# Pacing of the per-tile indirect gathers on the GpSimd queue in a GNN segment-sum kernel

A Trainium2 kernel in raw Bass, reviewed for correctness before it was run.

## The reference

~~~python
import numpy as np
import jax
import jax.numpy as jnp
def _softmax(x, axis=-1):
    return jax.nn.softmax(x, axis=axis)
def _gelu(x):
    return jax.nn.gelu(x, approximate=True)
def _silu(x):
    return jax.nn.silu(x)
def _sigmoid(x):
    return jax.nn.sigmoid(x)
def _layernorm(x, axis=-1, eps=1e-05):
    m = jnp.mean(x, axis=axis, keepdims=True)
    v = jnp.var(x, axis=axis, keepdims=True)
    return (x - m) / jnp.sqrt(v + eps)
def _scatter_add(tgt, idx, src, axis=0):
    return tgt.at[idx].add(src)
def _segment_sum(src, seg, n):
    return jax.ops.segment_sum(src, seg, n)
kernel_name = 'mk_gnn_resnorm_d1_gnn_r8_f7e9a5'
def setup_inputs(seed: int=0):
    np.random.seed(seed)
    _w = jnp.asarray
    def _rec_inputs():
        import jax
        import jax.numpy as jnp
        _gk = jax.random.key(seed)
        x = -0.000202 + 1 * jax.random.normal(jax.random.fold_in(_gk, 1), (12500, 64), jnp.float32)
        src = jax.random.randint(jax.random.fold_in(_gk, 2), (400000,), 0, 12500, jnp.int32)
        dst = jax.random.randint(jax.random.fold_in(_gk, 3), (400000,), 0, 12500, jnp.int32)
        _o = jnp.argsort(dst, stable=True)
        src = src[_o]
        dst = dst[_o]
        edge_attr_64 = -8.16379e-05 + 0.999858 * jax.random.normal(jax.random.fold_in(_gk, 12), (400000, 64), jnp.float32)
        edge_weight1 = jax.random.uniform(jax.random.fold_in(_gk, 13), (400000, 1), jnp.float32, 0.0, 0.999999)
        return (x, src, dst, edge_attr_64, edge_weight1)
    x, src, dst, edge_attr_64, edge_weight1 = _rec_inputs()
    def _L0_gnn_setup():
        import jax, jax.numpy as jnp
        import numpy as np
        N_SRC = 12500
        N_DST = 12500
        N_EDGES = 200000
        HID = 64
        key = jax.random.key(seed)
        ks = jax.random.split(key, 7)
        feat_src = jax.random.normal(ks[0], (N_SRC, HID), dtype=jnp.float32)
        review_feat = jax.random.normal(ks[1], (N_EDGES, HID), dtype=jnp.float32)
        edge_w = jax.random.uniform(ks[2], (N_EDGES, 1), dtype=jnp.float32)
        bound = float(np.sqrt(6.0 / (HID + HID)))
        node_w = jax.random.uniform(ks[3], (HID, HID), dtype=jnp.float32, minval=-bound, maxval=bound)
        review_w = jax.random.uniform(ks[4], (HID, HID), dtype=jnp.float32, minval=-bound, maxval=bound)
        src_idx = jax.random.randint(ks[5], (N_EDGES,), 0, N_SRC, dtype=jnp.int32)
        dst_idx = jax.random.randint(ks[6], (N_EDGES,), 0, N_DST, dtype=jnp.int32)
        return {'feat_src': feat_src, 'review_feat': review_feat, 'edge_w': edge_w, 'node_w': node_w, 'review_w': review_w, 'src_idx': src_idx, 'dst_idx': dst_idx}
    _L0_gnn_all = _L0_gnn_setup()
    _L0_gnn_in = {k: v for k, v in _L0_gnn_all.items() if k in ('node_w', 'review_w')}
    del _L0_gnn_all
    return {'x': x, 'src': src, 'dst': dst, 'edge_attr_64': edge_attr_64, 'edge_weight1': edge_weight1, 'L0_gnn_node_w': _L0_gnn_in['node_w'], 'L0_gnn_review_w': _L0_gnn_in['review_w']}
def reference(x, src, dst, edge_attr_64, edge_weight1, L0_gnn_node_w, L0_gnn_review_w):
    import jax
    import jax.numpy as jnp
    def _L0_gnn_ref(feat_src, review_feat, edge_w, node_w, review_w, src_idx, dst_idx):
        import jax, jax.numpy as jnp
        import numpy as np
        N_SRC = 12500
        N_DST = 12500
        N_EDGES = 200000
        HID = 64
        h = feat_src @ node_w.T
        rf = review_feat @ review_w.T
        m = (h[src_idx] + rf) * edge_w
        return jax.ops.segment_sum(m, dst_idx, num_segments=N_DST)
    x = _layernorm(x + _L0_gnn_ref(x, edge_attr_64, edge_weight1, L0_gnn_node_w, L0_gnn_review_w, src, dst), axis=-1)
    return x
_drawn_inputs = setup_inputs
def setup_inputs(seed=0):
    import zlib
    import numpy as np
    out = dict(_drawn_inputs(seed))
    spreads = {}
    factors = {}
    for name, (base, spread) in spreads.items():
        noise = np.random.default_rng([zlib.crc32(name.encode()), seed]).standard_normal(out[name].shape)
        drawn = base * np.exp(spread * noise) if base else spread * noise
        out[name] = jnp.asarray(drawn.astype(out[name].dtype))
    for name, factor in factors.items():
        out[name] = (out[name] * factor).astype(out[name].dtype)
    return out
~~~

## The kernel before

This version passed the check below.

Parts that the change does not touch are left out, as marked.

~~~python
from contextlib import ExitStack
import concourse.bass as bass
from concourse import mybir
ALU = mybir.AluOpType
ACT = mybir.ActivationFunctionType
F32 = mybir.dt.float32
F16 = mybir.dt.float16
BF16 = mybir.dt.bfloat16
I32 = mybir.dt.int32
U32 = mybir.dt.uint32
AX_X = mybir.AxisListType.X
P = 128
LO_BITS = 7
TILES = 25
SLOTS = 4
PARTS = 5
PART_BUFS = 3
WIN = 128
WIN_SHIFT = 7
GT = 18
HOT_BUFS = 3
SPAN = 7
CHUNKS = 88
STEPS = (2, 1, 2, 1, 2)
LAST_STEPS = (2, 2, 2, 2, 2, 2)
LATE_CHUNKS = 2
LN_EPS = 1e-5
def build(nc, x, src, dst, attr, weight, node_w, review_w, out):
    NODES, F = x.shape
    EDGES = src.shape[0]
    CHUNK = P * TILES
    ALL_CHUNKS = EDGES // CHUNK
    GROUP = GT * P
    COUNTED_FROM = CHUNKS * CHUNK
    COUNTED = (EDGES - COUNTED_FROM) // P
    GROUPS = (COUNTED - 1) // GT + 1
    GT0 = COUNTED - (GROUPS - 1) * GT
    PER_PART = TILES // PARTS
    NS = GT * SPAN
    HI = (NODES - 1) // P + 1
    HALF = HI * SPAN // 2
    ROUND_CHUNKS, ROUND_GROUPS = sum(STEPS), len(STEPS)
    ROUNDS = (GROUPS - 1 - len(LAST_STEPS)) // ROUND_GROUPS
# ... lines 44 to 48 left out
    assert GT0 >= HOT_BUFS and GT % HOT_BUFS == 0
    assert TILES == PARTS * PER_PART and WIN == 1 << WIN_SHIFT and P == 1 << LO_BITS
    assert HI % 2 == 0 and HALF <= 512 and HI * SPAN <= 2048 and NS <= P and ALL_CHUNKS <= P
    MAX_WINDOWS = (NODES - 1) // WIN + 1
    ALL_WINDOWS = MAX_WINDOWS * ALL_CHUNKS
    late_rows = range(((CHUNKS - LATE_CHUNKS) * NODES // ALL_CHUNKS - WIN) // P,
                      (CHUNKS * NODES // ALL_CHUNKS + 2 * WIN) // P + 1)
    LATE_NODES = (late_rows[0] * P, (late_rows[-1] + 1) * P)
    J = 8
# ... lines 58 to 60 left out
    BLOCKS = len(blocks)
    late = [b for b, (h, _) in enumerate(blocks) if h in late_rows]
    early = [b for b in range(BLOCKS) if b not in late]
    ACT_BLOCKS = len(early) // 2 + 1
    assert late_rows[-1] + 1 < NODES // P and late_rows[0] > 0
    BY_P = NODES // P
    G_DST_DMAS = 1 + (GT - 1) // GT0 + 1
    with ExitStack() as ctx:
        def sb(name, shape, dt=F32):
            return ctx.enter_context(nc.sbuf_tensor(name, shape, dt))
        def ps(name, shape, dt=F32):
            return ctx.enter_context(nc.psum_tensor(name, shape, dt))
        def sem(name):
            return ctx.enter_context(nc.semaphore(name))
# ... lines 75 to 79 left out
        dst_left = sb("dst_left", [P, TILES])
        scatter = sb("scatter", [P, PART_BUFS, PER_PART, WIN])
        x_tab = sb("x_tab", [P, HI, F])
        counts = sb("counts", [P, HI, NS])
# ... lines 84 to 89 left out
        KEY, LO, W1, W2, REL, W0 = range(6)
        packed = sb("packed", [GT, W0, P])
        cols = sb("cols", [P, W0 + 1, GT])
        slot_rel = sb("slot_rel", [NS, 1])
        slot_no = sb("slot_no", [NS, 1])
        spread = sb("spread", [GT, NS])
        hot_key = [sb(f"hot_key{b}", [P, HI * SPAN], BF16) for b in range(HOT_BUFS)]
        hot_lo = [sb(f"hot_lo{b}", [P, 3, P], BF16) for b in range(HOT_BUFS)]
        hot_rel = sb("hot_rel", [P, GT, SPAN])
        x_sums = sb("x_sums", [P, NS])
        attr_sums = sb("attr_sums", [P, NS])
        fold = sb("fold", [P, F])
        slot_rows = sb("slot_rows", [NS, 2 * F])
        slot_scatter = sb("slot_scatter", [NS, WIN])
        column = sb("column", [P, WIN])
        count16 = sb("count16", [P, HI * SPAN], F16)
        ident = sb("ident", [P, P])
        eps = sb("eps", [P, 1])
        lo_all = sb("lo_all", [P, ALL_CHUNKS])
        base_tab = sb("base_tab", [1, ALL_CHUNKS], I32)
        window_tab = sb("window_tab", [1, ALL_CHUNKS + 1], I32)
        group_tab = sb("group_tab", [1, GROUPS], I32)
        flag_tab = sb("flag_tab", [1, 2], I32)
        room = counts[:, :, :].rearrange("p h n -> p (h n)")
        def part(at, np_, shape, dt=F32):
            size = 1
            for n in shape:
                size *= n
            flat = room[0:np_, at:at + size]
            flat = flat.bitcast(dt) if dt != F32 else flat
            return at + size, flat.rearrange("p (a b) -> p a b", a=shape[0])
        at, dst_i = part(0, ALL_CHUNKS, [1, CHUNK], I32)
        at, ones = part(at, P, [1, P])
        at, lo_diag = part(at, ALL_CHUNKS, [1, ALL_CHUNKS])
        at, lo_hi_col = part(at, ALL_CHUNKS, [1, 2])
        at, lo_hi_row = part(at, 1, [2, ALL_CHUNKS])
        at, windows_i = part(at, 1, [2, ALL_CHUNKS], I32)
        at, windows_f = part(at, 1, [2, ALL_CHUNKS])
        at, g_dst = part(at, GROUPS, [GT, P], I32)
        at, g_lo_hi = part(at, GROUPS, [2, GT])
        at, g_wide = part(at, GROUPS, [2, GT])
        at, g_bad = part(at, GROUPS, [1, 8])
        at, slot_far = part(at, NS, [2, GT])
        at, g_row = part(at, 1, [1, GROUPS])
        at, g_worst = part(at, 1, [1, 2])
        at, calm = part(at, 1, [4, LATE_CHUNKS])
        assert at <= HI * NS
        w_both = sb("w_both", [F, 2 * F])
        w_t = sb("w_t", [2 * F, 2 * F])
        w_mean = sb("w_mean", [2 * F, 1])
        x_total = sb("x_total", [P, HI])
        size = 2 * J * F
        square = room[:, 0:size].rearrange("p (b j f) -> p b j f", b=2, j=J)
        var, std, rstd = (room[:, size + n * HI:size + (n + 1) * HI] for n in range(3))
        window_ps = ps("window_ps", [P, 512])
        count_ps = [ps(f"count_ps{b}", [P, 2, 512]) for b in range(2)]
        x_sums_ps = ps("x_sums_ps", [P, 512])
        attr_ps = ps("attr_ps", [P, 512])
        turn_ps = ps("turn_ps", [P, 512])
        table_ps, row_ps, w_t_ps = count_ps[0][:, 0, :], count_ps[0][:, 1, :], count_ps[1][:, 1, :]
        out_ps = [count_ps[b][:, :, :].rearrange("p a (j f) -> p (a j) f", f=2 * F) for b in range(2)]
        slot_rows_ps = x_sums_ps[0:NS, P:P + 2 * F]
        slot_window_ps = turn_ps[:, 256:256 + WIN]
        REL_COL = (W0 + 1) * GT
        dst_loaded = sem("dst_loaded")
        g_dst_loaded = sem("g_dst_loaded")
        w_loaded = sem("w_loaded")
        x_tab_loaded = sem("x_tab_loaded")
        pool_made = sem("pool_made")
        consts_ready = sem("consts_ready")
        dve_step = sem("dve_step")
        col_ready = sem("col_ready")
        rows_turned = sem("rows_turned")
        tables_ready = sem("tables_ready")
        w_turned = sem("w_turned")
        w_t_ready = sem("w_t_ready")
        src_landed = [sem(f"src_landed{s}") for s in range(SLOTS)]
        edge_landed = [sem(f"edge_landed{s}") for s in range(SLOTS)]
        gathers_begun = sem("gathers_begun")
        gathered = [[sem(f"gathered{s}_{q}") for q in range(PARTS)] for s in range(SLOTS)]
        slot_free = [sem(f"slot_free{s}") for s in range(SLOTS)]
        scatter_ready = [sem(f"scatter_ready{q}") for q in range(PARTS)]
        part_used = [sem(f"part_used{q}") for q in range(PARTS - PART_BUFS)]
        window_summed = sem("window_summed")
        window_added = sem("window_added")
        left_ready = sem("left_ready")
        g_rows_landed = sem("g_rows_landed")
        g_attr_landed = sem("g_attr_landed")
        prepared = sem("prepared")
        prep_step = sem("prep_step")
        turned = sem("turned")
        cols_ready = sem("cols_ready")
        hot_rel_ready = sem("hot_rel_ready")
        hot_ready = sem("hot_ready")
        counted = sem("counted")
        counts_read = sem("counts_read")
        attr_read = sem("attr_read")
        x_summed = sem("x_summed")
        x_read = sem("x_read")
        slots_turned = sem("slots_turned")
        slots_read = sem("slots_read")
        slots_hot = sem("slots_hot")
        slots_multiplied = sem("slots_multiplied")
        slots_added = sem("slots_added")
        sums_ready = sem("sums_ready")
        out_multiplied = sem("out_multiplied")
        out_added = sem("out_added")
        totals_ready = sem("totals_ready")
        centred = sem("centred")
        squared = sem("squared")
        var_ready = sem("var_ready")
        std_ready = sem("std_ready")
        rstd_ready = sem("rstd_ready")
        act_scaled = sem("act_scaled")
        pool_scaled = sem("pool_scaled")
        stored = sem("stored")
        block = ctx.enter_context(nc.Block())
        def by_partition(dram, c):
            return dram[bass.ds(c * CHUNK, CHUNK)].rearrange("(p k) -> p k", k=TILES)
        def tiles_of(g):
            return GT0 if isinstance(g, int) and g == 0 else GT
        def edges_of(g):
            if isinstance(g, int) and g == 0:
                return bass.ds(COUNTED_FROM, GT0 * P)
            return bass.ds(COUNTED_FROM + GT0 * P + (g - 1) * GROUP, GROUP)
        def tiles_before(g):
            return 0 if isinstance(g, int) and g == 0 else (g - 1) * GT + GT0
        weights = weight.rearrange("e a -> (e a)")
        def is_narrow(eng):
            return eng.value_load(flag_tab[0:1, 0:1], min_val=0, max_val=1)
        def is_calm(eng):
            return eng.value_load(flag_tab[0:1, 1:2], min_val=0, max_val=1)
        def at_slot(c):
            return c, c % SLOTS, c // SLOTS
        def round_steps(r):
            i = 0
            for n, size in enumerate(STEPS):
                chunks = [(r * ROUND_CHUNKS + k, k % SLOTS, r * (ROUND_CHUNKS // SLOTS) + k // SLOTS)
                          for k in range(i, i + size)]
                yield r * ROUND_GROUPS + n + 1, chunks
                i += size
        def each_chunk(eng, first, until, do):
            rounds = range(-(-first // SLOTS), until // SLOTS)
            for c in range(first, rounds[0] * SLOTS):
                do(*at_slot(c))
            with eng.Fori(rounds[0], rounds[-1] + 1) as r:
                for s in range(SLOTS):
                    do(r * SLOTS + s, s, r)
            for c in range((rounds[-1] + 1) * SLOTS, until):
                do(*at_slot(c))
        @block.sync
        def _(sp):
            def load_src(c, s):
                sp.dma_start(src_sb[s][:, :], by_partition(src, c)).then_inc(src_landed[s], 16)
            def load_rest(c, s):
                sp.dma_start(dst_sb[s][:, :], by_partition(dst, c)).then_inc(edge_landed[s], 16)
                sp.dma_start(w_sb[s][:, :], by_partition(weights, c)).then_inc(edge_landed[s], 16)
                sp.dma_start(rows[:, s, :, F:2 * F],
                             attr[bass.ds(c * CHUNK, CHUNK), :].rearrange("(p k) f -> p k f", k=TILES)
                             ).then_inc(edge_landed[s], 16)
            def load_chunk(c, s, r):
                sp.wait_ge(slot_free[s], r + 1)
                load_src(c, s)
                load_rest(c, s)
            for s in range(SLOTS):
                load_src(s, s)
            sp.dma_start(dst_i[:, 0, :], dst.rearrange("(c e) -> c e", e=CHUNK)).then_inc(dst_loaded, 16)
            sp.dma_start(g_dst[1:GROUPS, :, :], dst[COUNTED_FROM + GT0 * P:EDGES].rearrange(
                "(g t e) -> g t e", t=GT, e=P)).then_inc(g_dst_loaded, 16)
            for t0 in range(0, GT, GT0):
                n = min(GT0, GT - t0)
                sp.dma_start(g_dst[0:1, t0:t0 + n, :], dst[COUNTED_FROM:COUNTED_FROM + n * P].rearrange(
                    "(a t e) -> a t e", a=1, e=P)).then_inc(g_dst_loaded, 16)
            sp.dma_start(w_both[:, 0:F], node_w).then_inc(w_loaded, 16)
            sp.dma_start(w_both[:, F:2 * F], review_w).then_inc(w_loaded, 16)
            for s in range(SLOTS):
                load_rest(s, s)
            each_chunk(sp, SLOTS, CHUNKS, load_chunk)
            sp.wait_ge(tables_ready, 1)
            with sp.If(is_narrow(sp) == 0):
                each_chunk(sp, CHUNKS, ALL_CHUNKS, load_chunk)
            for n, b in enumerate(early + late):
                h0, j = blocks[b]
                if n < ACT_BLOCKS:
                    sp.wait_ge(act_scaled, n + 1)
                else:
                    sp.wait_ge(pool_scaled, n - ACT_BLOCKS + 1)
                whole = min(j, BY_P - h0)
                sp.dma_start(out[h0 * P:(h0 + whole) * P, :].rearrange("(h l) f -> l h f", l=P),
                             x_tab[:, h0:h0 + whole, :]).then_inc(stored, 16)
                if whole < j:
                    sp.dma_start(out[BY_P * P:NODES, :], x_tab[0:NODES - BY_P * P, BY_P, :]).then_inc(stored, 16)
            sp.wait_ge(stored, 16 * (BLOCKS + (BY_P < HI)))
        @block.gpsimd
        def _(pool):
            def gather_chunk(c, s, r):
                pool.wait_ge(src_landed[s], (r + 1) * 16)
                pool.wait_ge(slot_free[s], r + 1)
                pool.sem_inc(gathers_begun, 1)
                for k in range(TILES):
                    pool.indirect_dma_start(
                        out=rows[:, s, k, 0:F], out_offset=None, in_=x,
                        in_offset=bass.IndirectOffsetOnAxis(ap=src_sb[s][:, k:k + 1].bitcast(U32), axis=0),
                    ).then_inc(gathered[s][k // PER_PART], 16)
            pool.memset(ident[:, :], 0.0).then_inc(pool_made, 1)
            pool.memset(spread[:, :], 1.0).then_inc(pool_made, 1)
            pool.memset(fold[:, :], 0.0).then_inc(pool_made, 1)
            pool.iota(count16[:, :], pattern=[[1, HI * SPAN]], base=0, channel_multiplier=0,
                      allow_small_or_imprecise_dtypes=True).then_inc(pool_made, 1)
            pool.iota(column[:, :], pattern=[[1, WIN]], base=0, channel_multiplier=0,
                      allow_small_or_imprecise_dtypes=True).then_inc(pool_made, 1)
            pool.iota(slot_far[:, 0, :], pattern=[[-SPAN, GT]], base=0, channel_multiplier=1,
                      allow_small_or_imprecise_dtypes=True).then_inc(pool_made, 1)
            pool.wait_ge(pool_made, 6)
            pool.affine_select(out=ident[:, :], in_=ident[:, :], compare_op=ALU.not_equal, fill=1.0,
                               base=0, pattern=[[-1, P]], channel_multiplier=1).then_inc(pool_made, 1)
            pool.affine_select(out=fold[:, :], in_=fold[:, :], compare_op=ALU.not_equal, fill=1.0,
                               base=0, pattern=[[-1, F]], channel_multiplier=1).then_inc(pool_made, 1)
            pool.affine_select(out=spread[:, :], in_=spread[:, :], compare_op=ALU.is_ge, fill=0.0,
                               base=0, pattern=[[1, NS]], channel_multiplier=-SPAN).then_inc(pool_made, 1)
            pool.wait_ge(pool_made, 9)
            pool.affine_select(out=fold[:, :], in_=fold[:, :], compare_op=ALU.not_equal, fill=1.0,
                               base=-F, pattern=[[-1, F]], channel_multiplier=1).then_inc(pool_made, 1)
            pool.affine_select(out=spread[:, :], in_=spread[:, :], compare_op=ALU.is_ge, fill=0.0,
                               base=SPAN - 1, pattern=[[-1, NS]], channel_multiplier=SPAN).then_inc(pool_made, 1)
            each_chunk(pool, 0, CHUNKS, gather_chunk)
            pool.wait_ge(tables_ready, 1)
            with pool.If(is_narrow(pool) == 0):
                each_chunk(pool, CHUNKS, ALL_CHUNKS, gather_chunk)
            for n, b in enumerate((early + late)[ACT_BLOCKS:]):
                h0, j = blocks[b]
                y = x_tab[:, h0:h0 + j, :]
                pool.wait_ge(rstd_ready, ACT_BLOCKS + n + 1)
                pool.tensor_tensor(y, y, rstd[:, h0:h0 + j].unsqueeze(2).to_broadcast([P, j, F]), ALU.mult
                                   ).then_inc(pool_scaled, 1)
        @block.vector
        def _(dve):
            steps = 0
            def step(ins):
                nonlocal steps
                steps += 1
                ins.then_inc(dve_step, 1)
                dve.wait_ge(dve_step, steps)
            def add_chunk(c, s, r, first=None):
                base = dve.value_load(base_tab[0:1, bass.ds(c, 1)], min_val=0, max_val=NODES - 1)
                if first is None:
                    first = dve.value_load(window_tab[0:1, bass.ds(c, 1)], min_val=0, max_val=ALL_WINDOWS)
                until = dve.value_load(window_tab[0:1, bass.ds(c + 1, 1)], min_val=0, max_val=ALL_WINDOWS)
                dve.wait_ge(edge_landed[s], (r + 1) * 48)
                dve.wait_ge(left_ready, first + c + 1)
                dve.tensor_scalar(dst_left[:, :], dst_sb[s][:, :], lo_all[:, bass.ds(c, 1)], None, ALU.subtract
                                  ).then_inc(left_ready, 1)
                with dve.Fori(first, until) as w:
                    dve.wait_ge(left_ready, w + c + 2)
                    for q in range(PARTS):
                        if q >= PART_BUFS:
                            dve.wait_ge(part_used[q - PART_BUFS], w + 1)
                        for i in range(PER_PART):
                            k = q * PER_PART + i
                            made = dve.tensor_scalar(scatter[:, q % PART_BUFS, i, :], column[:, :],
                                                     dst_left[:, k:k + 1], w_sb[s][:, k:k + 1],
                                                     ALU.is_equal, ALU.mult)
                        made.then_inc(scatter_ready[q], 1)
                    dve.wait_ge(window_summed, w + 1)
                    dve.wait_ge(window_added, w + 1)
                    dve.tensor_scalar(dst_left[:, :], dst_left[:, :], float(WIN), None, ALU.subtract
                                      ).then_inc(left_ready, 1)
                    to = nc.s_assert_within(
                        base + (w - first) * WIN, 0, NODES - 1, skip_runtime_bounds_check_because=
                        "a chunk's last window begins at or before its largest dst, which is a node")
                    dve.tensor_tensor(sums[:, bass.ds(to, WIN)], sums[:, bass.ds(to, WIN)],
                                      window_ps[:, 0:WIN], ALU.add).then_inc(window_added, 1)
                dve.sem_inc(slot_free[s], 1)
                return until
            def prepare(g):
                nt = tiles_of(g)
                dve.wait_ge(g_rows_landed, (g + 1) * 48)
                if not (isinstance(g, int) and g == 0):
                    dve.wait_ge(turned, g)
                src_i, dst_i, w_i = g_idx[0:nt, 0, :], g_idx[0:nt, 1, :], g_w[0:nt, :]
                cut, pack, parts = w_cut[0:nt, :, :], packed[0:nt, :, :], hi_lo[0:nt, :, :]
                dve.tensor_reduce(tile_first[0:nt, :], dst_i, AX_X, ALU.min).then_inc(prep_step, 1)
                dve.tensor_scalar(parts[:, 0, :], src_i, LO_BITS, None, ALU.arith_shift_right)
                dve.tensor_scalar(parts[:, 1, :], src_i, P - 1, None, ALU.bitwise_and)
                dve.tensor_copy(cut[:, 0, :], w_i).then_inc(prep_step, 1)
                dve.wait_ge(prep_step, 5 * g + 2)
                dve.tensor_scalar(pack[:, REL, :], dst_i, tile_first[0:nt, 0:1], None, ALU.subtract)
                dve.tensor_tensor(pack[:, W1, :], w_i, cut[:, 0, :], ALU.subtract).then_inc(prep_step, 1)
                dve.wait_ge(prep_step, 5 * g + 3)
                dve.tensor_copy(cut[:, 1, :], pack[:, W1, :]).then_inc(prep_step, 1)
                dve.scalar_tensor_tensor(pack[:, KEY, :], parts[:, 0, :], float(SPAN), pack[:, REL, :],
                                         ALU.mult, ALU.add)
                dve.tensor_copy(pack[:, LO, :], parts[:, 1, :]).then_inc(prep_step, 1)
                dve.wait_ge(prep_step, 5 * g + 5)
                dve.tensor_tensor(pack[:, W2, :], pack[:, W1, :], cut[:, 1, :], ALU.subtract
                                  ).then_inc(prepared, 1)
            def make_hot(g, tiles):
                n0 = tiles_before(g)
                for t in tiles:
                    h = t % HOT_BUFS
                    if t >= HOT_BUFS:
                        dve.wait_ge(counted, n0 + t - HOT_BUFS + 1)
                    dve.tensor_scalar(hot_key[h][:, :], count16[:, :], cols[:, KEY, t:t + 1], None, ALU.is_equal)
                    for i, part in enumerate((W0, W1, W2)):
                        made = dve.tensor_scalar(hot_lo[h][:, i, :], count16[:, 0:P], cols[:, LO, t:t + 1],
                                                 cols[:, part, t:t + 1], ALU.is_equal, ALU.mult)
                    made.then_inc(hot_ready, 1)
            def begin_hot(g):
                dve.wait_ge(cols_ready, g + 1)
                n0, nt = tiles_before(g), tiles_of(g)
                if not (isinstance(g, int) and g == 0):
                    dve.wait_ge(counted, n0)
                rel = hot_rel[:, 0:nt, :]
                dve.tensor_tensor(rel, column[:, 0:SPAN].unsqueeze(1).to_broadcast([P, nt, SPAN]),
                                  cols[:, REL, 0:nt].unsqueeze(2).to_broadcast([P, nt, SPAN]), ALU.is_equal
                                  ).then_inc(hot_rel_ready, 1)
                dve.wait_ge(hot_rel_ready, g * 2 + 1)
                dve.tensor_tensor(rel, rel, cols[:, W0, 0:nt].unsqueeze(2).to_broadcast([P, nt, SPAN]), ALU.mult
                                  ).then_inc(hot_rel_ready, 1)
                make_hot(g, range(HOT_BUFS))
            def make_slots_hot(g):
                dve.wait_ge(cols_ready, g + 1)
                dve.tensor_scalar(slot_scatter[:, :], column[0:NS, :], slot_rel[:, 0:1], None, ALU.is_equal
                                  ).then_inc(slots_hot, 1)
            def add_slots(g, until):
                base = dve.value_load(group_tab[0:1, bass.ds(g, 1)], min_val=0, max_val=NODES - 1)
                dve.wait_ge(window_added, until + 1)
                dve.wait_ge(slots_multiplied, g + 1)
                dve.tensor_tensor(sums[:, bass.ds(base, WIN)], sums[:, bass.ds(base, WIN)],
                                  slot_window_ps, ALU.add).then_inc(slots_added, 1)
                dve.wait_ge(slots_added, g + 1)
            def total_nodes():
                dve.wait_ge(x_tab_loaded, 32 if NODES % P else 16)
                for h0, j in blocks:
                    made = dve.tensor_reduce(x_total[:, h0:h0 + j], x_tab[:, h0:h0 + j, :], AX_X, ALU.add)
                made.then_inc(totals_ready, 1)
                dve.wait_ge(totals_ready, 1)
            def centre(b):
                h0, j = blocks[b]
                y = x_tab[:, h0:h0 + j, :]
                dve.scalar_tensor_tensor(y, x_total[:, h0:h0 + j].unsqueeze(2).to_broadcast([P, j, F]), -1.0 / F, y,
                                         ALU.mult, ALU.add).then_inc(centred, 1)
            def finish(which, before):
                centre(which[0])
                for n in range(len(which) + 2):
                    if n < len(which):
                        h0, j = blocks[which[n]]
                        y = x_tab[:, h0:h0 + j, :]
                        dve.wait_ge(centred, before + n + 1)
                        dve.wait_ge(out_multiplied, before + n + 1)
                        dve.tensor_tensor(y, y, out_ps[(before + n) % 2][:, 0:j, 0:F], ALU.add).then_inc(out_added, 1)
                    if n + 1 < len(which):
                        centre(which[n + 1])
                    if 1 <= n <= len(which):
                        h0, j = blocks[which[n - 1]]
                        dve.wait_ge(squared, before + n)
                        dve.tensor_reduce(var[:, h0:h0 + j], square[:, (before + n - 1) % 2, 0:j, :], AX_X, ALU.add
                                          ).then_inc(var_ready, 1)
                    if n >= 2:
                        h0, j = blocks[which[n - 2]]
                        dve.wait_ge(std_ready, before + n - 1)
                        dve.reciprocal(rstd[:, h0:h0 + j], std[:, h0:h0 + j]).then_inc(rstd_ready, 1)
            def sums_are_ready(until):
                dve.wait_ge(window_added, until + 1)
                dve.sem_inc(sums_ready, 1)
            for s in range(SLOTS):
                dve.sem_inc(slot_free[s], 1)
            dve.memset(ones, 1.0)
            dve.memset(eps[:, :], LN_EPS)
            dve.memset(x_sums[:, :], 0.0)
            dve.memset(attr_sums[:, :], 0.0)
            dve.memset(slot_rel[:, :], -1.0)
            dve.memset(x_tab[:, HI - 1, :], 0.0).then_inc(consts_ready, 1)
            dve.memset(sums[:, :], 0.0).then_inc(window_added, 1)
            dve.wait_ge(pool_made, 11)
            step(dve.tensor_scalar(slot_far[:, 1, :], slot_far[:, 0, :], 0.0, float(P), ALU.is_lt, ALU.mult))
            step(dve.scalar_tensor_tensor(slot_far[:, 1, :], slot_far[:, 1, :], float(P), slot_far[:, 0, :],
                                          ALU.mult, ALU.add))
            dve.tensor_reduce(slot_no[:, :], slot_far[:, 1, :], AX_X, ALU.min)
            dve.tensor_scalar(spread[0:1, :], spread[0:1, :], 1.0, None, ALU.subtract)
            dve.wait_ge(dst_loaded, 16)
            dve.tensor_reduce(lo_hi_col[:, 0, 1:2], dst_i[:, 0, :], AX_X, ALU.max)
            step(dve.tensor_reduce(lo_hi_col[:, 0, 0:1], dst_i[:, 0, :], AX_X, ALU.min))
            dve.tensor_scalar(lo_diag[:, 0, :], ident[0:ALL_CHUNKS, 0:ALL_CHUNKS], lo_hi_col[:, 0, 0:1], None, ALU.mult)
            dve.wait_ge(g_dst_loaded, G_DST_DMAS * 16)
            dve.tensor_reduce(g_lo_hi[:, 0, :], g_dst, AX_X, ALU.min)
            step(dve.tensor_reduce(g_lo_hi[:, 1, :], g_dst, AX_X, ALU.max))
            dve.tensor_tensor(g_wide[:, 0, :], g_lo_hi[:, 1, :], g_lo_hi[:, 0, :], ALU.subtract)
            step(dve.tensor_scalar(g_wide[:, 1, :], g_lo_hi[:, 0, :], g_lo_hi[:, 0, 0:1], None, ALU.subtract))
            dve.tensor_reduce(g_bad[:, 0, 0:1], g_wide[:, 0, :], AX_X, ALU.max)
            dve.tensor_reduce(g_bad[:, 0, 1:2], g_wide[:, 1, :], AX_X, ALU.max)
            step(dve.tensor_reduce(g_bad[:, 0, 2:3], g_wide[:, 1, :], AX_X, ALU.min))
            dve.tensor_scalar(g_bad[:, 0, 3:4], g_bad[:, 0, 0:1], float(SPAN), None, ALU.is_ge)
            dve.tensor_scalar(g_bad[:, 0, 4:5], g_bad[:, 0, 1:2], float(WIN - SPAN + 1), None, ALU.is_ge)
            step(dve.tensor_scalar(g_bad[:, 0, 5:6], g_bad[:, 0, 2:3], 0.0, None, ALU.is_lt))
            step(dve.tensor_tensor(g_bad[:, 0, 6:7], g_bad[:, 0, 3:4], g_bad[:, 0, 4:5], ALU.add))
            dve.tensor_tensor(g_bad[:, 0, 7:8], g_bad[:, 0, 6:7], g_bad[:, 0, 5:6], ALU.add).then_inc(col_ready, 1)
            dve.wait_ge(rows_turned, 1)
            dve.tensor_copy(lo_hi_row, row_ps[0:1, 0:2 * ALL_CHUNKS].rearrange("p (a c) -> p a c", a=2))
            dve.tensor_copy(g_row[:, 0, :], row_ps[0:1, 256:256 + GROUPS])
            dve.tensor_copy(group_tab[:, :], row_ps[0:1, 320:320 + GROUPS])
# ... lines 491 to 657 left out
        def _(pe):
            def sum_chunk(c, s, r, first=None):
# ... lines 660 to 662 left out
                with pe.Fori(first, until) as w:
                    pe.wait_ge(edge_landed[s], (r + 1) * 48)
                    pe.wait_ge(window_added, w + 1)
                    for k in range(TILES):
                        if k % PER_PART == 0:
                            pe.wait_ge(scatter_ready[k // PER_PART], w + 1)
                            pe.wait_ge(gathered[s][k // PER_PART], (r + 1) * (16 * PER_PART))
                        q, i = divmod(k, PER_PART)
                        done = pe.matmul(window_ps[:, 0:WIN], rows[:, s, k, :], scatter[:, q % PART_BUFS, i, :],
                                         start=(k == 0), stop=(k == TILES - 1))
                        if i == PER_PART - 1 and q < PARTS - PART_BUFS:
                            done.then_inc(part_used[q], 1)
                    done.then_inc(window_summed, 1)
# ... lines 676 to 791 left out
INPUTS = ["x", "src", "dst", "edge_attr_64", "edge_weight1", "L0_gnn_node_w", "L0_gnn_review_w"]
def kernel(**inputs):
# ... lines 794 to 798 left out
    for name in INPUTS:
        a = np.ascontiguousarray(inputs[name])
        arrays[name] = a
        args.append(nc.dram_tensor(name, a.shape, mybir.dt.from_np(a.dtype), kind="ExternalInput").ap())
    out = nc.dram_tensor("out", arrays["x"].shape, F32, kind="ExternalOutput").ap()
# ... lines 804 to 807 left out
~~~

## The change

The change limits how many indirect row gathers the GpSimd queue holds in flight. Before gather `k` of a chunk is issued, the queue waits until gather `k - 2` has been counted on its part's semaphore, so about two gathers are outstanding at a time. It reuses the existing `gathered[s][q]` semaphores and derives the wait value from the round `r` and the tile's place in its part. The consumers, the tile layout and the data moved stay as they were.

~~~diff
--- before.py
+++ after.py
@@ -286,8 +286,11 @@
                 pool.wait_ge(src_landed[s], (r + 1) * 16)
                 pool.wait_ge(slot_free[s], r + 1)
                 pool.sem_inc(gathers_begun, 1)
                 for k in range(TILES):
+                    if k >= 2:
+                        q, i = divmod(k - 2, PER_PART)
+                        pool.wait_ge(gathered[s][q], r * (16 * PER_PART) + 16 * (i + 1))
                     pool.indirect_dma_start(
                         out=rows[:, s, k, 0:F], out_offset=None, in_=x,
                         in_offset=bass.IndirectOffsetOnAxis(ap=src_sb[s][:, k:k + 1].bitcast(U32), axis=0),
                     ).then_inc(gathered[s][k // PER_PART], 16)
~~~

## The check

The check is the build for the chip, then a run in the instruction-level simulator with its race detector on. The run must end, and the outputs must be finite and agree with the reference within bounds. The ways it can end:

A. it passes
B. a data race: two accesses to the same memory (SBUF, PSUM or DRAM) that nothing orders, a PSUM bank conflict among them
C. a semaphore race: a wait that different increments can meet, or an increment or clear that is not ordered with a wait and can change what the wait sees
D. deadlock or hang: instructions wait on each other for ever, whether the build finds the cycle, the simulator stops, or the run times out
E. NaN or inf turns up in an output or on the way
F. wrong values: finite, but they differ from the reference by more than the check allows
G. a read of memory that was never written or still holds another tile's data, or an access out of bounds
H. the build refuses the kernel: no space, an operand or instruction that the hardware rules do not allow, or a check of the builder such as low-precision accumulation
I. the chip stops the program with an error

## The review, before the run

**What changed.** Only `gather_chunk` on the Pool queue changes. It gains 23 waits per chunk on semaphores that Pool's own DMAs raise. No buffer, bank, shape or dtype changes.

**Value arithmetic.** `TILES` is 25 and both `PARTS` and `PER_PART` are 5. Each `gathered[s][q]` rises by 5 * 16 = 80 per chunk in slot `s`. Entering round `r` it stands at 80r. For tile `j = k - 2`, `divmod(j, 5)` gives the right part, and the target is 80r + 16(i+1). The `k // PER_PART` increments use the same part numbering.

**Round bounds.** Chunks 0..87 run as `r` = 0..21. The fallback runs `r` = 22..30, then chunk 124 as slot 0, `r` = 31. The base 80r is right in each case.

**Deadlock.** Every target counts only gathers issued earlier: for tile `k`, part `q` already has at least i+1 gathers issued. Those DMAs finish without further help from Pool. `gathers_begun` is still raised before the first gather. No cycle is visible, and the added latency only slows the kernel.

**Rows buffer.** `rows[:, s, k, 0:F]` is written by the gather and read by PE after `pe.wait_ge(gathered[s][k // PER_PART], (r + 1) * (16 * PER_PART))`. That wait asks for the full 80 of the part, so it still covers all five gathers. Reuse is still guarded by `pool.wait_ge(slot_free[s], r + 1)`. The index tile is guarded by `src_landed[s]`, which has one DMA per round. Data order is as before.

**Carry-over between rounds.** `slot_free` follows the DVE's wait on `window_summed`, and those matmuls follow the full part waits. No gather of round r-1 can still be raising the semaphore in round r.

**What a partial wait proves.** This deserves the least trust. Take slot 0, round 0:

- k = 0 issues, +16 on `gathered[0][0]`.
- k = 1 issues, +16 on the same semaphore, with no wait between them.
- k = 2 waits for `gathered[0][0] >= 16`. Both gathers are in flight. Gather 0 or gather 1 can supply the 16, or a mixture of their per-engine +1 writes can.

The wait is meant to say that gather 0 has landed, but the value does not identify it. The Trainium skill's DMA page (DMA: Bandwidth & Descriptors) states that nothing orders two DMAs on one queue at completion. It adds that two in flight on one semaphore can fill each other's count, so only the full total is meaningful.

The pattern repeats at k = 3, 4 and 5, with targets 32, 48 and 64. At k = 5, gathers 3 and 4 are both outstanding on part 0. At k = 6 the target is 80 and gather 5 belongs to part 1, so that wait is exact. At k = 7 the target is 16 on part 1 with gathers 5 and 6 in flight, so the ambiguity returns. Per chunk, the waits for j = 4, 9, 14 and 19 are exact and the other 19 are ambiguous.

No data depends on these waits, so wrong values are unlikely. A detector that checks whether a wait is met by a determined set of increments would still object, at the first chunk. The rest of the visible code avoids this form: `edge_landed` is awaited at 48 for three loads, `src_landed` has one load per round, and PE waits for a whole part.

**What could make it pass.** A model that treats gathers on one Pool queue as completing in order would make each partial target determined. The code gives no evidence for that.

**Build.** Wait values such as `r * 80 + 16 * (i + 1)` have the form PE already uses. Extra register pressure on Pool is a small risk.

**Numerics.** Unchanged.

Chances: A 20%, B 2%, C 72%, D 2%, E 0.5%, F 1%, G 0.5%, H 2%, I 0%.

Forecast: C

## The result

The version failed with a semaphore race.

~~~text
SemaphoreRace: Pool (I-309) waits for semaphore $121 gathered0_0 >= 16, which can be met by Pool (I-299) (incremented it to 16) and also by Pool (I-302) (incremented it to 32): on hardware the wait may pass after either.
~~~

## The repair

A later version passed the same check. Against the failing version:

~~~diff
--- before.py
+++ after.py
@@ -14,21 +14,21 @@
 TILES = 25
 SLOTS = 4
 PARTS = 5
 PART_BUFS = 3
 WIN = 128
 WIN_SHIFT = 7
 GT = 18
 HOT_BUFS = 3
 SPAN = 7
-CHUNKS = 88
-STEPS = (2, 1, 2, 1, 2)
-LAST_STEPS = (2, 2, 2, 2, 2, 2)
+CHUNKS = 80
+STEPS = (1, 1, 1, 1, 2, 1, 1, 1, 1, 2)
+LAST_STEPS = (2, 2)
 LATE_CHUNKS = 2
 LN_EPS = 1e-5
 def build(nc, x, src, dst, attr, weight, node_w, review_w, out):
     NODES, F = x.shape
     EDGES = src.shape[0]
     CHUNK = P * TILES
     ALL_CHUNKS = EDGES // CHUNK
     GROUP = GT * P
     COUNTED_FROM = CHUNKS * CHUNK
@@ -81,19 +81,19 @@
         scatter = sb("scatter", [P, PART_BUFS, PER_PART, WIN])
         x_tab = sb("x_tab", [P, HI, F])
         counts = sb("counts", [P, HI, NS])
         g_idx = sb("g_idx", [GT, 2, P], I32)
         g_w = sb("g_w", [GT, P])
         g_attr = sb("g_attr", [P, GT, F])
         hi_lo = sb("hi_lo", [GT, 2, P], I32)
         tile_first = sb("tile_first", [GT, 1])
         w_cut = sb("w_cut", [GT, 2, P], BF16)
-        KEY, LO, W1, W2, REL, W0 = range(6)
+        KEY, LO, REL, W1, W2, W0 = range(6)
         packed = sb("packed", [GT, W0, P])
         cols = sb("cols", [P, W0 + 1, GT])
         slot_rel = sb("slot_rel", [NS, 1])
         slot_no = sb("slot_no", [NS, 1])
         spread = sb("spread", [GT, NS])
         hot_key = [sb(f"hot_key{b}", [P, HI * SPAN], BF16) for b in range(HOT_BUFS)]
         hot_lo = [sb(f"hot_lo{b}", [P, 3, P], BF16) for b in range(HOT_BUFS)]
         hot_rel = sb("hot_rel", [P, GT, SPAN])
         x_sums = sb("x_sums", [P, NS])
@@ -269,33 +269,31 @@
             with sp.If(is_narrow(sp) == 0):
                 each_chunk(sp, CHUNKS, ALL_CHUNKS, load_chunk)
             for n, b in enumerate(early + late):
                 h0, j = blocks[b]
                 if n < ACT_BLOCKS:
                     sp.wait_ge(act_scaled, n + 1)
                 else:
                     sp.wait_ge(pool_scaled, n - ACT_BLOCKS + 1)
                 whole = min(j, BY_P - h0)
-                sp.dma_start(out[h0 * P:(h0 + whole) * P, :].rearrange("(h l) f -> l h f", l=P),
-                             x_tab[:, h0:h0 + whole, :]).then_inc(stored, 16)
+                if whole:
+                    sp.dma_start(out[h0 * P:(h0 + whole) * P, :].rearrange("(h l) f -> l h f", l=P),
+                                 x_tab[:, h0:h0 + whole, :]).then_inc(stored, 16)
                 if whole < j:
                     sp.dma_start(out[BY_P * P:NODES, :], x_tab[0:NODES - BY_P * P, BY_P, :]).then_inc(stored, 16)
-            sp.wait_ge(stored, 16 * (BLOCKS + (BY_P < HI)))
+            sp.wait_ge(stored, 16 * (sum(h0 < BY_P for h0, _ in blocks) + (BY_P < HI)))
         @block.gpsimd
         def _(pool):
             def gather_chunk(c, s, r):
                 pool.wait_ge(src_landed[s], (r + 1) * 16)
                 pool.wait_ge(slot_free[s], r + 1)
                 pool.sem_inc(gathers_begun, 1)
                 for k in range(TILES):
-                    if k >= 2:
-                        q, i = divmod(k - 2, PER_PART)
-                        pool.wait_ge(gathered[s][q], r * (16 * PER_PART) + 16 * (i + 1))
                     pool.indirect_dma_start(
                         out=rows[:, s, k, 0:F], out_offset=None, in_=x,
                         in_offset=bass.IndirectOffsetOnAxis(ap=src_sb[s][:, k:k + 1].bitcast(U32), axis=0),
                     ).then_inc(gathered[s][k // PER_PART], 16)
             pool.memset(ident[:, :], 0.0).then_inc(pool_made, 1)
             pool.memset(spread[:, :], 1.0).then_inc(pool_made, 1)
             pool.memset(fold[:, :], 0.0).then_inc(pool_made, 1)
             pool.iota(count16[:, :], pattern=[[1, HI * SPAN]], base=0, channel_multiplier=0,
                       allow_small_or_imprecise_dtypes=True).then_inc(pool_made, 1)
@@ -387,21 +385,21 @@
                 dve.tensor_tensor(pack[:, W2, :], pack[:, W1, :], cut[:, 1, :], ALU.subtract
                                   ).then_inc(prepared, 1)
             def make_hot(g, tiles):
                 n0 = tiles_before(g)
                 for t in tiles:
                     h = t % HOT_BUFS
                     if t >= HOT_BUFS:
                         dve.wait_ge(counted, n0 + t - HOT_BUFS + 1)
                     dve.tensor_scalar(hot_key[h][:, :], count16[:, :], cols[:, KEY, t:t + 1], None, ALU.is_equal)
-                    for i, part in enumerate((W0, W1, W2)):
-                        made = dve.tensor_scalar(hot_lo[h][:, i, :], count16[:, 0:P], cols[:, LO, t:t + 1],
-                                                 cols[:, part, t:t + 1], ALU.is_equal, ALU.mult)
+                    made = dve.scalar_tensor_tensor(
+                        hot_lo[h][:, :, :], count16[:, 0:P].unsqueeze(1).to_broadcast([P, 3, P]), cols[:, LO, t:t + 1],
+                        cols[:, W1:W0 + 1, t].unsqueeze(2).to_broadcast([P, 3, P]), ALU.is_equal, ALU.mult)
                     made.then_inc(hot_ready, 1)
             def begin_hot(g):
                 dve.wait_ge(cols_ready, g + 1)
                 n0, nt = tiles_before(g), tiles_of(g)
                 if not (isinstance(g, int) and g == 0):
                     dve.wait_ge(counted, n0)
                 rel = hot_rel[:, 0:nt, :]
                 dve.tensor_tensor(rel, column[:, 0:SPAN].unsqueeze(1).to_broadcast([P, nt, SPAN]),
                                   cols[:, REL, 0:nt].unsqueeze(2).to_broadcast([P, nt, SPAN]), ALU.is_equal
~~~

## Which parts matter

Each of these was run through the same check:

- only the part of the repair at lines 23 to 25 (from `CHUNKS = 88`) of the failing version: was refused by the build ("AssertionError: DMA operand x_tab has a count of 0 in its last dimension (access pattern [[6272, 128], [1, 0]], [step, count] per dimension): it is an empty slice. Skip the dma_start when the slice is empty /   line 807, in kernel: build(nc, *args, out) /   line 240, in build: @block.sync")
- only the part of the repair at lines 90 to 90 (from `KEY, LO, W1, W2, REL, W0 = range(6)`) of the failing version: failed with a semaphore race, as before
- only the part of the repair at lines 278 to 282 (from `sp.dma_start(out[h0 * P:(h0 + whole) * P, :].rearrange("(h l) f -> l h`) of the failing version: failed with a semaphore race, as before
- only the part of the repair at lines 290 to 292 (from `if k >= 2:`) of the failing version: passed the check
- only the part of the repair at lines 396 to 398 (from `for i, part in enumerate((W0, W1, W2)):`) of the failing version: was refused by the build ("AssertionError: Failed to broadcast [[108, 128], [18, 4], [1, 1]] to [128, 3, 128] /   line 328, in build: @block.vector /   line 523, in _: begin_hot(0)")

## Why

**The lines.** The fault is the wait added to `gather_chunk`, together with the increment it reads:

- `pool.wait_ge(gathered[s][q], r * (16 * PER_PART) + 16 * (i + 1))`
- `).then_inc(gathered[s][k // PER_PART], 16)`

All five gathers of a part raise one semaphore by 16 each. In 19 of its 23 uses per chunk the added wait asks for a value below what the gathers already issued will bring. Such a value counts increments but does not say which gather made them.

**How the message comes about.** The message names `gathered0_0 >= 16`, which is slot 0, part 0. Each round adds 5 * 16 = 80 to that semaphore. A target of 16 therefore fixes `r` = 0 and `i` = 0, which is `k` = 2 of the first chunk.

The queue's order at that point is as follows:

1. The gather for `k` = 0 is issued without a wait. It is I-299.
2. The gather for `k` = 1 is issued without a wait. It is I-302.
3. At `k` = 2, `divmod(0, 5)` gives part 0 and `i` = 0, and I-309 waits for 16.

Only these two gathers can have raised the semaphore by then, so the two increments in the message are theirs. Either one can supply the 16, and nothing orders their completion. The checker reports that the wait may pass after either.

The same form recurs at `k` = 3, 4 and 5, with targets 32, 48 and 64. In each case one more gather of the part has been issued than the target needs. At `k` = 6 the target is 80 and exactly five gathers of part 0 have been issued, so that wait is determined. Of the 23 added waits per chunk, four are determined (`k` = 6, 11, 16, 21). The other 19 are not. The run reported only the first of them.

**What repairs it.** Deleting the three lines from `if k >= 2:` passed the check on its own. The remaining reader shown, `pe.wait_ge(gathered[s][k // PER_PART], (r + 1) * (16 * PER_PART))`, asks for the whole 80, which fewer than all five gathers cannot reach. The deletion removes the ambiguous waits themselves, so it is a cure and not a way of hiding them. The price is that the pacing is gone.

**What has nothing to do with it.** The other parts, each run alone, did not pass:

- The column reorder (`KEY, LO, REL, W1, W2, W0`) failed with the same semaphore race.
- The guarded output store (`if whole:`) failed with the same semaphore race.
- The new `CHUNKS` and `STEPS` were refused by the build, because an `x_tab` operand became an empty slice. The guarded store addresses that case.
- The single `scalar_tensor_tensor` in `make_hot` was refused because `W1:W0 + 1` spans four columns until the reorder makes it three.

The two refused runs stopped in the build and say nothing about the race.

**Keeping the pacing.** Two forms would give a determined wait, both not run. One is to wait at a part boundary for an earlier part's full total, such as `gathered[s][q - 2]` at `(r + 1) * 80` for `q` of 2 or more. The other is a separate semaphore for each gather in flight, with PE's wait changed to cover those semaphores.

The evidence does not settle whether pacing the gathers would have gained any time.

## On a chip

The wait really is ambiguous on a chip: the Trainium skill's page "DMA: Bandwidth & Descriptors" states that two DMAs in flight on one semaphore can fill each other's count, so a wait for a partial count can pass before the earlier one has fully landed. By the code shown, the harm would be looser pacing and not wrong data, since no data access relies on the partial counts and PE still waits for a part's full 80. No chip run is shown.

## The review in hindsight

The review named both the fault and the letter. The deciding step was to list what is in flight at the first added wait: "k = 2 waits for `gathered[0][0] >= 16`. Both gathers are in flight. Gather 0 or gather 1 can supply the 16". The tool message describes that same wait, with the same value and the same two gathers.

Two further steps kept the forecast on C. One was to separate the four waits that ask for everything issued on a part from the 19 that do not. The other was to see that PE's wait for the full part total still protects the data. The second set aside the data race and the wrong values, although the ambiguous waits prove nothing about a particular gather.

The review left 20% for a checker that treats gathers on one queue as completing in order. The run shows that this checker does not.

## What to carry to other kernels

When a change adds a wait on a semaphore that several DMAs raise, list every DMA, from any engine, that can have raised it by the time the wait passes, and add up their increments. If the target is less than that sum and more than what is already known to have landed, and nothing orders the completion of these DMAs, the wait does not say which DMA has finished, even when all of them come from one queue. Wait for the full total of that list, or give each DMA in flight its own semaphore. Reusing a semaphore whose existing reader waits for the whole total does not make partial values of it meaningful.
